# Layer 1's pairwise-interaction product moved to split float32r operands, with the drain of the transposed z tiles shared between ScalarE and VectorE

A Trainium2 kernel in raw Bass, reviewed for correctness before it was run.

## The reference

~~~python
import numpy as np
import jax
import jax.numpy as jnp
def _softmax(x, axis=-1):
    return jax.nn.softmax(x, axis=axis)
def _gelu(x):
    return jax.nn.gelu(x, approximate=True)
def _silu(x):
    return jax.nn.silu(x)
def _sigmoid(x):
    return jax.nn.sigmoid(x)
def _layernorm(x, axis=-1, eps=1e-05):
    m = jnp.mean(x, axis=axis, keepdims=True)
    v = jnp.var(x, axis=axis, keepdims=True)
    return (x - m) / jnp.sqrt(v + eps)
def _scatter_add(tgt, idx, src, axis=0):
    return tgt.at[idx].add(src)
def _segment_sum(src, seg, n):
    return jax.ops.segment_sum(src, seg, n)
kernel_name = 'mk_dlrm_tower_d1_rec_r8_5eaf27'
def setup_inputs(seed: int=0):
    np.random.seed(seed)
    _w = jnp.asarray
    def _rec_inputs():
        import jax
        import jax.numpy as jnp
        _tk = jax.random.key(seed)
        ids = jnp.stack([jax.random.randint(jax.random.fold_in(_tk, 200 + f), (2048,), 0, v, jnp.int32) for f, v in enumerate([125000, 1000, 1000, 12500, 12500, 1000, 1250, 1000, 1000, 1250, 1000, 1000, 12500, 12500, 1250, 1250, 1000, 1250, 12500, 12500, 1000, 1250, 1250, 1250, 1250, 12500])], axis=1)
        tbl_0 = 0.05 * jax.random.normal(jax.random.fold_in(_tk, 500 + 0), (125000, 128), jnp.float32)
        tbl_1 = 0.05 * jax.random.normal(jax.random.fold_in(_tk, 500 + 1), (1000, 128), jnp.float32)
        tbl_2 = 0.05 * jax.random.normal(jax.random.fold_in(_tk, 500 + 2), (1000, 128), jnp.float32)
        tbl_3 = 0.05 * jax.random.normal(jax.random.fold_in(_tk, 500 + 3), (12500, 128), jnp.float32)
        tbl_4 = 0.05 * jax.random.normal(jax.random.fold_in(_tk, 500 + 4), (12500, 128), jnp.float32)
        tbl_5 = 0.05 * jax.random.normal(jax.random.fold_in(_tk, 500 + 5), (1000, 128), jnp.float32)
        tbl_6 = 0.05 * jax.random.normal(jax.random.fold_in(_tk, 500 + 6), (1250, 128), jnp.float32)
        tbl_7 = 0.05 * jax.random.normal(jax.random.fold_in(_tk, 500 + 7), (1000, 128), jnp.float32)
        tbl_8 = 0.05 * jax.random.normal(jax.random.fold_in(_tk, 500 + 8), (1000, 128), jnp.float32)
        tbl_9 = 0.05 * jax.random.normal(jax.random.fold_in(_tk, 500 + 9), (1250, 128), jnp.float32)
        tbl_10 = 0.05 * jax.random.normal(jax.random.fold_in(_tk, 500 + 10), (1000, 128), jnp.float32)
        tbl_11 = 0.05 * jax.random.normal(jax.random.fold_in(_tk, 500 + 11), (1000, 128), jnp.float32)
        tbl_12 = 0.05 * jax.random.normal(jax.random.fold_in(_tk, 500 + 12), (12500, 128), jnp.float32)
        tbl_13 = 0.05 * jax.random.normal(jax.random.fold_in(_tk, 500 + 13), (12500, 128), jnp.float32)
        tbl_14 = 0.05 * jax.random.normal(jax.random.fold_in(_tk, 500 + 14), (1250, 128), jnp.float32)
        tbl_15 = 0.05 * jax.random.normal(jax.random.fold_in(_tk, 500 + 15), (1250, 128), jnp.float32)
        tbl_16 = 0.05 * jax.random.normal(jax.random.fold_in(_tk, 500 + 16), (1000, 128), jnp.float32)
        tbl_17 = 0.05 * jax.random.normal(jax.random.fold_in(_tk, 500 + 17), (1250, 128), jnp.float32)
        tbl_18 = 0.05 * jax.random.normal(jax.random.fold_in(_tk, 500 + 18), (12500, 128), jnp.float32)
        tbl_19 = 0.05 * jax.random.normal(jax.random.fold_in(_tk, 500 + 19), (12500, 128), jnp.float32)
        tbl_20 = 0.05 * jax.random.normal(jax.random.fold_in(_tk, 500 + 20), (1000, 128), jnp.float32)
        tbl_21 = 0.05 * jax.random.normal(jax.random.fold_in(_tk, 500 + 21), (1250, 128), jnp.float32)
        tbl_22 = 0.05 * jax.random.normal(jax.random.fold_in(_tk, 500 + 22), (1250, 128), jnp.float32)
        tbl_23 = 0.05 * jax.random.normal(jax.random.fold_in(_tk, 500 + 23), (1250, 128), jnp.float32)
        tbl_24 = 0.05 * jax.random.normal(jax.random.fold_in(_tk, 500 + 24), (1250, 128), jnp.float32)
        tbl_25 = 0.05 * jax.random.normal(jax.random.fold_in(_tk, 500 + 25), (12500, 128), jnp.float32)
        _rk = jax.random.fold_in(_tk, 7)
        r_dense_x = -0.000514642 + 1.00011 * jax.random.normal(jax.random.fold_in(_rk, 101), (2048, 128), jnp.float32)
        W_top1 = 0.0456912 * jax.random.normal(jax.random.fold_in(_tk, 801), (479, 512), jnp.float32)
        W_top2 = 0.0441942 * jax.random.normal(jax.random.fold_in(_tk, 802), (512, 256), jnp.float32)
        W_top3 = 0.0625 * jax.random.normal(jax.random.fold_in(_tk, 803), (256, 1), jnp.float32)
        b_top1 = jnp.zeros((512,), jnp.float32)
        b_top2 = jnp.zeros((256,), jnp.float32)
        return (r_dense_x, ids, tbl_0, tbl_1, tbl_2, tbl_3, tbl_4, tbl_5, tbl_6, tbl_7, tbl_8, tbl_9, tbl_10, tbl_11, tbl_12, tbl_13, tbl_14, tbl_15, tbl_16, tbl_17, tbl_18, tbl_19, tbl_20, tbl_21, tbl_22, tbl_23, tbl_24, tbl_25, W_top1, b_top1, W_top2, b_top2, W_top3)
    r_dense_x, ids, tbl_0, tbl_1, tbl_2, tbl_3, tbl_4, tbl_5, tbl_6, tbl_7, tbl_8, tbl_9, tbl_10, tbl_11, tbl_12, tbl_13, tbl_14, tbl_15, tbl_16, tbl_17, tbl_18, tbl_19, tbl_20, tbl_21, tbl_22, tbl_23, tbl_24, tbl_25, W_top1, b_top1, W_top2, b_top2, W_top3 = _rec_inputs()
    def _L0_rec_setup():
        import jax, jax.numpy as jnp
        import numpy as np
        F = 26
        D = 128
        B = 2048
        _TRIU_I, _TRIU_J = np.triu_indices(F + 1, k=1)
        _TRIU_I = jnp.asarray(_TRIU_I)
        _TRIU_J = jnp.asarray(_TRIU_J)
        key = jax.random.key(seed)
        k1, k2 = jax.random.split(key)
        sparse_x = jax.random.normal(k1, (B, F, D), dtype=jnp.float32)
        dense_x = jax.random.normal(k2, (B, D), dtype=jnp.float32)
        return {'sparse_x': sparse_x, 'dense_x': dense_x}
    _L0_rec_all = _L0_rec_setup()
    _L0_rec_in = {k: v for k, v in _L0_rec_all.items() if k in ()}
    del _L0_rec_all
    return {'r_dense_x': r_dense_x, 'ids': ids, 'tbl_0': tbl_0, 'tbl_1': tbl_1, 'tbl_2': tbl_2, 'tbl_3': tbl_3, 'tbl_4': tbl_4, 'tbl_5': tbl_5, 'tbl_6': tbl_6, 'tbl_7': tbl_7, 'tbl_8': tbl_8, 'tbl_9': tbl_9, 'tbl_10': tbl_10, 'tbl_11': tbl_11, 'tbl_12': tbl_12, 'tbl_13': tbl_13, 'tbl_14': tbl_14, 'tbl_15': tbl_15, 'tbl_16': tbl_16, 'tbl_17': tbl_17, 'tbl_18': tbl_18, 'tbl_19': tbl_19, 'tbl_20': tbl_20, 'tbl_21': tbl_21, 'tbl_22': tbl_22, 'tbl_23': tbl_23, 'tbl_24': tbl_24, 'tbl_25': tbl_25, 'W_top1': W_top1, 'b_top1': b_top1, 'W_top2': W_top2, 'b_top2': b_top2, 'W_top3': W_top3}
def reference(r_dense_x, ids, tbl_0, tbl_1, tbl_2, tbl_3, tbl_4, tbl_5, tbl_6, tbl_7, tbl_8, tbl_9, tbl_10, tbl_11, tbl_12, tbl_13, tbl_14, tbl_15, tbl_16, tbl_17, tbl_18, tbl_19, tbl_20, tbl_21, tbl_22, tbl_23, tbl_24, tbl_25, W_top1, b_top1, W_top2, b_top2, W_top3):
    import jax
    import jax.numpy as jnp
    def _L0_rec_ref(sparse_x, dense_x):
        import jax, jax.numpy as jnp
        import numpy as np
        F = 26
        D = 128
        B = 2048
        _TRIU_I, _TRIU_J = np.triu_indices(F + 1, k=1)
        _TRIU_I = jnp.asarray(_TRIU_I)
        _TRIU_J = jnp.asarray(_TRIU_J)
        combined = jnp.concatenate([sparse_x, dense_x[:, None, :]], axis=1)
        interact = jnp.einsum('bfd,bgd->bfg', combined, combined)
        return interact[:, _TRIU_I, _TRIU_J]
    e = jnp.stack([tbl_0[ids[:, 0]], tbl_1[ids[:, 1]], tbl_2[ids[:, 2]], tbl_3[ids[:, 3]], tbl_4[ids[:, 4]], tbl_5[ids[:, 5]], tbl_6[ids[:, 6]], tbl_7[ids[:, 7]], tbl_8[ids[:, 8]], tbl_9[ids[:, 9]], tbl_10[ids[:, 10]], tbl_11[ids[:, 11]], tbl_12[ids[:, 12]], tbl_13[ids[:, 13]], tbl_14[ids[:, 14]], tbl_15[ids[:, 15]], tbl_16[ids[:, 16]], tbl_17[ids[:, 17]], tbl_18[ids[:, 18]], tbl_19[ids[:, 19]], tbl_20[ids[:, 20]], tbl_21[ids[:, 21]], tbl_22[ids[:, 22]], tbl_23[ids[:, 23]], tbl_24[ids[:, 24]], tbl_25[ids[:, 25]]], axis=1)
    z = _L0_rec_ref(e, r_dense_x)
    z = z.reshape(z.shape[0], -1)
    h = jnp.concatenate([z, r_dense_x], axis=1)
    h = jnp.maximum(h @ W_top1 + b_top1, 0.0)
    h = jnp.maximum(h @ W_top2 + b_top2, 0.0)
    y = h @ W_top3
    return y
_drawn_inputs = setup_inputs
def setup_inputs(seed=0):
    import zlib
    import numpy as np
    out = dict(_drawn_inputs(seed))
    spreads = {'b_top1': (0.0, 0.1), 'b_top2': (0.0, 0.1)}
    factors = {}
    for name, (base, spread) in spreads.items():
        noise = np.random.default_rng([zlib.crc32(name.encode()), seed]).standard_normal(out[name].shape)
        drawn = base * np.exp(spread * noise) if base else spread * noise
        out[name] = jnp.asarray(drawn.astype(out[name].dtype))
    for name, factor in factors.items():
        out[name] = (out[name] * factor).astype(out[name].dtype)
    return out
~~~

## The kernel before

This version passed the check below.

~~~python
import concourse.bass as bass
from concourse import mybir
from contextlib import ExitStack
def dlrm_tower(nc, dense, ids, tables, w1, b1, w2, b2, w3, out):
    fp32, f32r = mybir.dt.float32, mybir.dt.float32r
    fp16, i32 = mybir.dt.float16, mybir.dt.int32
    ALU = mybir.AluOpType
    ACT = mybir.ActivationFunctionType
    P = 128
    B, D = dense.shape
    NF = len(tables)
    F = NF + 1
    FP = 32
    TILES = B // P
    SUPER = TILES // 2
    SB = 2 * P
    N1, N2 = w1.shape[1], w2.shape[1]
    PAIRS = F * (F - 1) // 2
    ZC = 3
    ZK = PAIRS // ZC
    QUADS = P // 4
    LOOKUPS = [[1, 2], [5, 7], [8], [10]]
    ONEHOT = [f for group in LOOKUPS for f in group]
    GROUPS = [[0, 3, 6, 9], [12, 13, 14, 15], [16, 17, 18, 19], [20, 21, 22, 23], [4, 11], [24, 25, NF]]
    SLOTS = [f for group in GROUPS for f in group]
    GATHERED = [f for f in SLOTS if f != NF]
    DENSE_SLOT = SLOTS.index(NF)
    NG, NO = len(GATHERED), len(ONEHOT)
    ROWS = tables[ONEHOT[0]].shape[0]
    CH = 8
    RP = ROWS // CH
    NL = len(LOOKUPS)
    AT = [sum(len(x) for x in LOOKUPS[:g]) for g in range(NL)]
    HOTS = 3
    GP = 8
    QG = QUADS // GP
    assert QG * 4 * F <= 512
    assert sorted(ONEHOT + SLOTS) == list(range(F)) and all(tables[f].shape[0] == ROWS for f in ONEHOT)
    def numbered(start, names):
        return {name: ((start + n) % 2, (start + n) // 2 + 1) for n, name in enumerate(names)}
    ID = [("ids", g) for g in range(NL)]
    ROWT = [[("rows", t, g) for g in range(len(GROUPS))] for t in range(2)]
    ORDER = ROWT[0][:3] + [("z", 1)] + ROWT[0][3:] + ID + [("z", 0)] + ROWT[1]
    AHEAD = ID
    PER = len(ORDER)
    BEFORE = numbered(0, AHEAD)
    first_order = [x for x in ORDER if x != ("z", 1)]
    last_order = [x for x in ORDER if x not in AHEAD + [("z", 0)]] + [("z", 0)]
    n1 = len(AHEAD) + len(first_order)
    FIRST = numbered(len(AHEAD), first_order)
    STEADY = numbered(n1, ORDER)
    LAST = numbered(n1 + PER * (SUPER - 2), last_order)
    AFTER = numbered(n1 + PER * (SUPER - 2) + len(last_order), [("z", 1)])
    assert PER % 2 == 0
    WHOLE = slice(0, SB)
    TILE = [slice(0, P), slice(P, SB)]
    def fill_of(s, name):
        if isinstance(s, int):
            if s < 0:
                return BEFORE[name]
            if s == 0:
                return FIRST[name]
            if s == SUPER - 1:
                return LAST[name]
            if s == SUPER:
                return AFTER[name]
        bank, count = STEADY[name]
        return bank, (s - 1) * (PER // 2) + count
    ctx = ExitStack()
    with ctx:
        def sb(name, shape, dt):
            return ctx.enter_context(nc.sbuf_tensor(name, shape, dt))
        def pb(name, shape, dt):
            return ctx.enter_context(nc.psum_tensor(name, shape, dt))
        def sem(name):
            return ctx.enter_context(nc.semaphore(name))
        gather_ids = sb("gather_ids", [P, 2, NF], i32)
        ids_rows = sb("ids_rows", [P, SB], fp16)
        minus_row = sb("minus_row", [P, 1], fp32)
        ident = sb("ident", [P, P], fp32)
        ident16 = sb("ident16", [P, P], fp16)
        table_hi = sb("table_hi", [RP, NO, CH, D], f32r)
        table_lo = sb("table_lo", [RP, NO, CH, D], f32r)
        ids_all = sb("ids_all", [P, NL, 2, SB], fp16)
        onehot = sb("onehot", [RP, HOTS, CH, SB], f32r)
        rows = sb("rows", [P, 2, NG + 1, D], fp32)
        features = sb("features", [P, 2, SB, FP], fp32)
        table_raw = features[0:RP, 1].rearrange("p c f -> p (c f)")[:, 0:NO * CH * D].rearrange("p (o k d) -> p o k d", o=NO, k=CH)
        raw_words = features[:, 0].rearrange("p c f -> p (c f)")
        ids_raw = raw_words[:, 0:TILES * NF].bitcast(i32).rearrange("p (t f) -> p t f", t=TILES)
        ids_half = raw_words[:, TILES * NF:TILES * NF + SB // 2].bitcast(fp16).rearrange("p (t k) -> p t k", t=2)[:, :, 0:SUPER * NO]
        denseT = sb("denseT", [P, 2, SB], fp32)
        grams = sb("grams", [P, F, QUADS], fp32)
        gramsT = sb("gramsT", [P, F, FP], fp32)
        z = sb("z", [P, 2, PAIRS], fp32)
        zT = sb("zT", [ZK, ZC, SB], fp32)
        h1 = sb("h1", [P, N1 // P, SB], fp32)
        h2 = sb("h2", [P, N2 // P, SB], fp32)
        y = sb("y", [P, TILES], fp32)
        w1z = sb("w1z", [ZK, ZC, N1], fp32)
        w1d = sb("w1d", [P, N1], fp32)
        w2_sb = sb("w2_sb", [P, N1 // P, N2], fp32)
        w3_sb = sb("w3_sb", [P, N2 // P], fp32)
        b1_sb = sb("b1_sb", [P, N1 // P], fp32)
        b2_sb = sb("b2_sb", [P, N2 // P], fp32)
        fillp = [pb(f"fillp{i}", [P, 512], fp32) for i in range(2)]
        lookp = pb("lookp", [P, 512], fp32)
        gramp = [pb(f"gramp{i}", [P, 512], fp32) for i in range(3)]
        mlpp = pb("mlpp", [P, 2, 512], fp32)
        idsp = mlpp[0:SUPER * NO, 0, 0:P].bitcast(fp16)
        ids_loaded = sem("ids_loaded")
        gather_ids_loaded = [sem(f"gather_ids_loaded{i}") for i in range(2)]
        table_loaded = [sem(f"table_loaded{k}") for k in range(NO)]
        weights_loaded = sem("weights_loaded")
        rows_gathered = [sem(f"rows_gathered{i}") for i in range(2)]
        dense_loaded = [sem(f"dense_loaded{i}") for i in range(2)]
        gather_begun = sem("gather_begun")
        out_stored = sem("out_stored")
        zeroed = sem("zeroed")
        ids_rows_zeroed = sem("ids_rows_zeroed")
        ident_made = sem("ident_made")
        ident16_made = sem("ident16_made")
        ids_cast = sem("ids_cast")
        ids_transposed = sem("ids_transposed")
        ids_ready = sem("ids_ready")
        hi_ready = sem("hi_ready")
        lo_ready = sem("lo_ready")
        pads_zeroed = sem("pads_zeroed")
        onehot_built = sem("onehot_built")
        looked_up = sem("looked_up")
        lookup_drained = sem("lookup_drained")
        rows_numbered = sem("rows_numbered")
        bank_filled = [sem(f"bank_filled{i}") for i in range(2)]
        bank_drained = [sem(f"bank_drained{i}") for i in range(2)]
        gram_filled = sem("gram_filled")
        gram_drained = sem("gram_drained")
        gram_turned = sem("gram_turned")
        z_packed = sem("z_packed")
        h1_filled = sem("h1_filled")
        h1_ready = sem("h1_ready")
        h2_filled = sem("h2_filled")
        h2_ready = sem("h2_ready")
        y_filled = sem("y_filled")
        y_ready = sem("y_ready")
        block = ctx.enter_context(nc.Block())
        def wait_filled(eng, s, name):
            bank, count = fill_of(s, name)
            eng.wait_ge(bank_filled[bank], count)
            return bank
        def wait_drained(eng, s, name):
            bank, count = fill_of(s, name)
            eng.wait_ge(bank_drained[bank], count)
        def run_of(fs):
            return slice(fs[0], fs[-1] + 1, fs[1] - fs[0] if len(fs) > 1 else 1)
        dense_v = dense.rearrange("(p t) d -> p t d", t=TILES)
        @block.sync
        def _(sp):
            ids_v = ids.rearrange("(p t) f -> p t f", t=TILES)
            def load_ids(t, tile):
                sp.dma_start(gather_ids[:, t, :], ids_v[:, tile, :]).then_inc(gather_ids_loaded[t], 16)
            load_ids(0, 0)
            sp.dma_start(ids_raw[:, :, :], ids_v).then_inc(ids_loaded, 16)
            load_ids(1, 1)
            def load_dense(t, tile):
                sp.dma_start(rows[:, t, DENSE_SLOT, :], dense_v[:, tile, :]).then_inc(dense_loaded[t], 16)
            for k, f in enumerate(ONEHOT):
                sp.dma_start(table_raw[:, k], tables[f].rearrange("(p k) d -> p k d", k=CH)).then_inc(table_loaded[k], 16)
                if k < 2:
                    load_dense(k, k)
            sp.dma_start(w1z[:, :, :], w1[0:PAIRS, :].rearrange("(c p) n -> p c n", c=ZC)).then_inc(weights_loaded, 16)
            sp.dma_start(w1d[:, :], w1[PAIRS:PAIRS + D, :]).then_inc(weights_loaded, 16)
            sp.dma_start(w2_sb[:, :, :], w2.rearrange("(c p) n -> p c n", p=P)).then_inc(weights_loaded, 16)
            sp.dma_start(w3_sb[:, :], w3.rearrange("(c p) o -> p (c o)", p=P),
                         allow_slow_non_contiguous=True).then_inc(weights_loaded, 16)
            sp.dma_start(b1_sb[:, :], b1.rearrange("(c p) -> p c", p=P),
                         allow_slow_non_contiguous=True).then_inc(weights_loaded, 16)
            sp.dma_start(b2_sb[:, :], b2.rearrange("(c p) -> p c", p=P),
                         allow_slow_non_contiguous=True).then_inc(weights_loaded, 16)
            with sp.Fori(1, SUPER) as s:
                for t in range(2):
                    wait_drained(sp, s - 1, ROWT[t][-1])
                    load_ids(t, bass.ds(s * 2 + t, 1))
                    load_dense(t, bass.ds(s * 2 + t, 1))
            sp.wait_ge(y_ready, SUPER)
            sp.dma_start(out.rearrange("(p t) o -> p (t o)", t=TILES), y[:, :]).then_inc(out_stored, 16)
            sp.wait_ge(out_stored, 16)
        WEIGHTS = 6 * 16
        @block.gpsimd
        def _(pool):
            pool.memset(ids_rows[:, :].bitcast(fp32), 0.0).then_inc(ids_rows_zeroed, 1)
            pool.wait_ge(zeroed, 1)
            pool.affine_select(out=ident[:, :], in_=ident[:, :], compare_op=ALU.not_equal, fill=1.0,
                               base=0, pattern=[[-1, P]], channel_multiplier=1).then_inc(ident_made, 1)
            pool.iota(minus_row[:, :], [[0, 1]], base=0, channel_multiplier=-CH,
                      allow_small_or_imprecise_dtypes=True).then_inc(rows_numbered, 1)
            def gather(t, s):
                pool.wait_ge(gather_ids_loaded[t], (s + 1) * 16)
                pool.sem_inc(gather_begun, 1)
                for f in GATHERED:
                    pool.indirect_dma_start(
                        rows[:, t, SLOTS.index(f), :], None, tables[f],
                        bass.IndirectOffsetOnAxis(ap=gather_ids[:, t, f:f + 1], axis=0)).then_inc(rows_gathered[t], 16)
            for t in range(2):
                gather(t, 0)
            with pool.Fori(1, SUPER) as s:
                for t in range(2):
                    wait_drained(pool, s - 1, ROWT[t][-1])
                    gather(t, s)
        @block.tensor
        def _(pe):
            def open_fill(s, name):
                bank, count = fill_of(s, name)
                if not isinstance(count, int) or count > 1:
                    pe.wait_ge(bank_drained[bank], count - 1)
                return bank
            def ids_fill(it, s, g):
                bank = open_fill(it, ("ids", g))
                for j in range(len(LOOKUPS[g])):
                    row = ident16[:, bass.ds(s * NO + AT[g] + j, 1)].to_broadcast([P, P])
                    last = pe.matmul(fillp[bank][:, j * SB:(j + 1) * SB], row, ids_rows[:, :], start=True, stop=True)
                last.then_inc(bank_filled[bank], 1)
            def lookup_half(s, g, j, half):
                k = AT[g] + j
                if half == 0:
                    pe.wait_ge(onehot_built, s * NO + k + 1)
                    if isinstance(s, int) and s == 0:
                        pe.wait_ge(hi_ready, k + 1)
                elif isinstance(s, int) and s == 0:
                    pe.wait_ge(lo_ready, k + 1)
                if j == 0 and half == 0 and not (isinstance(s, int) and s == 0 and g == 0):
                    pe.wait_ge(lookup_drained, s * NL + g)
                table = (table_hi, table_lo)[half]
                for c in range(CH):
                    last = pe.matmul(lookp[:, j * SB:(j + 1) * SB], table[:, k, c, :], onehot[:, k % HOTS, c, :],
                                     start=(half == 0 and c == 0), stop=(half == 1 and c == CH - 1))
                if half == 1:
                    last.then_inc(looked_up, 1)
            def lookup(s, g):
                for j in range(len(LOOKUPS[g])):
                    for half in range(2):
                        lookup_half(s, g, j, half)
            def rows_fill(s, t, g):
                bank = open_fill(s, ("rows", t, g))
                if g == 0:
                    pe.wait_ge(rows_gathered[t], (s + 1) * (16 * NG))
                if g == len(GROUPS) - 1:
                    pe.wait_ge(dense_loaded[t], (s + 1) * 16)
                slot = sum(len(x) for x in GROUPS[:g])
                for j in range(len(GROUPS[g])):
                    last = pe.transpose(fillp[bank][:, j * D:(j + 1) * D], rows[:, t, slot + j, :], ident[:, :])
                last.then_inc(bank_filled[bank], 1)
            def z_fill(it, s, t):
                bank = open_fill(it, ("z", t))
                pe.wait_ge(z_packed, s * 2 + t + 1)
                for c in range(ZC):
                    last = pe.transpose(fillp[bank][0:ZK, c * P:(c + 1) * P], z[:, t, c * ZK:(c + 1) * ZK], ident[:, :])
                last.then_inc(bank_filled[bank], 1)
            def gram(s, parity, t):
                for name in ROWT[t][-2:]:
                    wait_drained(pe, s, name)
                pe.wait_ge(lookup_drained, s * NL + NL)
                for g in range(GP):
                    if g >= 3:
                        pe.wait_ge(gram_drained, (s * 2 + t) * GP + g - 2)
                    elif g == 0 and not (isinstance(s, int) and s == 0 and t == 0):
                        pe.wait_ge(gram_drained, (s * 2 + t) * GP)
                    for q in range(QG):
                        at = t * P + 4 * (g * QG + q)
                        quad = features[:, parity, at:at + 4, :]
                        last = pe.matmul(gramp[g % 3][:, q * 4 * F:(q + 1) * 4 * F],
                                         quad.rearrange("d j f -> d (j f)"), quad[:, :, 0:F], start=True, stop=True)
                    last.then_inc(gram_filled, 1)
            def units(n, cols=WHOLE):
                return mlpp[:, n // 2, n % 2 * SB + cols.start:n % 2 * SB + cols.stop]
            def layer1_dense(parity, half):
                for n in (2 * half, 2 * half + 1):
                    pe.matmul(units(n), w1d[:, n * P:(n + 1) * P], denseT[:, parity, :],
                              start=(n % 2 == 0), stop=False, skip_group_check=True)
            def layer1(it, n, cols=WHOLE, last_z=1):
                if n == 0:
                    wait_drained(pe, it, ("z", last_z))
                for c in range(ZC):
                    last = pe.matmul(units(n, cols), w1z[:, c, n * P:(n + 1) * P], zT[:, c, cols],
                                     start=False, stop=(c == ZC - 1), skip_group_check=True)
                if n % 2 == 1 and last_z == 1:
                    last.then_inc(h1_filled, 1)
            def layer2(u, n):
                if n == 0:
                    pe.wait_ge(h1_ready, u * 2 + 2)
                for c in range(N1 // P):
                    last = pe.matmul(units(n), w2_sb[:, c, n * P:(n + 1) * P], h1[:, c, :],
                                     start=(c == 0), stop=(c == N1 // P - 1))
                if n == 1:
                    last.then_inc(h2_filled, 1)
            def layer3(u):
                pe.wait_ge(h2_ready, u + 1)
                for t in range(2):
                    for c in range(N2 // P):
                        last = pe.matmul(mlpp[:, 1, t:t + 1], h2[:, c, t * P:(t + 1) * P], w3_sb[:, c:c + 1],
                                         start=(c == 0), stop=(c == N2 // P - 1))
                last.then_inc(y_filled, 1)
            def next_layer1(u):
                pe.wait_ge(y_ready, u + 1)
            def superblock(s, parity):
                mlp = not (isinstance(s, int) and s == 0)
                ahead = not (isinstance(s, int) and s == SUPER - 1)
                rows_fill(s, 0, 0)
                rows_fill(s, 0, 1)
                if mlp:
                    layer1_dense(1 - parity, 0)
                rows_fill(s, 0, 2)
                if mlp:
                    layer1_dense(1 - parity, 1)
                    z_fill(s, s - 1, 1)
                rows_fill(s, 0, 3)
                rows_fill(s, 0, 4)
                if mlp:
                    layer1(s, 0)
                rows_fill(s, 0, 5)
                if mlp:
                    layer1(s, 1)
                    layer1(s, 2)
                if ahead:
                    ids_fill(s, s + 1, 0)
                if mlp:
                    layer1(s, 3)
                if ahead:
                    ids_fill(s, s + 1, 1)
                gram(s, parity, 0)
                if not ahead:
                    rows_fill(s, 1, 0)
                    rows_fill(s, 1, 1)
                    layer2(s - 1, 0)
                    rows_fill(s, 1, 2)
                    rows_fill(s, 1, 3)
                    layer2(s - 1, 1)
                    rows_fill(s, 1, 4)
                    rows_fill(s, 1, 5)
                    z_fill(s, s, 0)
                    layer3(s - 1)
                    gram(s, parity, 1)
                    next_layer1(s - 1)
                    layer1_dense(parity, 0)
                    layer1_dense(parity, 1)
                    for n in range(N1 // P):
                        layer1(s, n, TILE[0], 0)
                    z_fill(SUPER, s, 1)
                    for n in range(N1 // P):
                        layer1(SUPER, n, TILE[1], 1)
                    layer2(s, 0)
                    layer2(s, 1)
                    layer3(s)
                    return
                lookup(s + 1, 0)
                if mlp:
                    layer2(s - 1, 0)
                ids_fill(s, s + 1, 2)
                ids_fill(s, s + 1, 3)
                if mlp:
                    layer2(s - 1, 1)
                z_fill(s, s, 0)
                lookup(s + 1, 1)
                rows_fill(s, 1, 0)
                rows_fill(s, 1, 1)
                lookup_half(s + 1, 2, 0, 0)
                rows_fill(s, 1, 2)
                rows_fill(s, 1, 3)
                lookup_half(s + 1, 2, 0, 1)
                rows_fill(s, 1, 4)
                rows_fill(s, 1, 5)
                if mlp:
                    layer3(s - 1)
                gram(s, parity, 1)
                if mlp:
                    next_layer1(s - 1)
                lookup(s + 1, 3)
            pe.wait_ge(ident16_made, 1)
            pe.wait_ge(ids_cast, 1)
            for t in range(2):
                last = pe.transpose(idsp[:, t * P:(t + 1) * P], ids_half[:, t, :], ident16[:, :])
            last.then_inc(ids_transposed, 1)
            pe.wait_ge(ids_ready, 1)
            pe.wait_ge(ident_made, 1)
            for g in range(NL):
                ids_fill(-1, 0, g)
            for g in range(NL):
                lookup(0, g)
            pe.wait_ge(pads_zeroed, 2)
            superblock(0, 0)
            pe.wait_ge(weights_loaded, WEIGHTS)
            with pe.Fori(0, SUPER // 2 - 1) as i:
                superblock(i * 2 + 1, 1)
                superblock(i * 2 + 2, 0)
            superblock(SUPER - 1, 1)
        @block.scalar
        def _(act):
            def copy(o, i):
                return act.activation(o, i, ACT.Copy)
            def drain_rows(s, parity, t, g):
                bank = wait_filled(act, s, ("rows", t, g))
                dst = features[:, parity, t * P:(t + 1) * P, :].rearrange("d (q j) f -> d f j q", j=4)
                src = fillp[bank][:, :].rearrange("d (f j q) -> d f j q", j=4, q=QUADS)
                fs = GROUPS[g]
                if NF in fs:
                    copy(dst[:, run_of(fs)], src[:, 0:len(fs)])
                    at = fs.index(NF) * P
                    last = copy(denseT[:, parity, t * P:(t + 1) * P], fillp[bank][:, at:at + P])
                else:
                    last = copy(dst[:, run_of(fs)], src[:, 0:len(fs)])
                last.then_inc(bank_drained[bank], 1)
            def drain_gram(s, t, g):
                act.wait_ge(gram_filled, s * (2 * GP) + GP * t + g + 1)
                for j in range(4):
                    src = gramp[g % 3][32 * j:32 * j + 32, 0:QG * 4 * F].rearrange("f (q c) -> f c q", q=QG)
                    last = copy(grams[32 * j:32 * j + 32, :, g * QG:(g + 1) * QG], src[:, j * F:(j + 1) * F])
                last.then_inc(gram_drained, 1)
            def drain_ids(it, g):
                bank = wait_filled(act, it, ("ids", g))
                n = len(LOOKUPS[g]) * SB
                act.activation(ids_all[:, g].rearrange("p j c -> p (j c)")[:, 0:n], fillp[bank][:, 0:n], ACT.Identity,
                               bias=minus_row[:, :]).then_inc(bank_drained[bank], 1)
            def drain_lookup(s, parity, g):
                act.wait_ge(looked_up, s * NO + AT[g] + len(LOOKUPS[g]))
                dst = features[:, parity, :, :].rearrange("d c f -> d f c")[:, run_of(LOOKUPS[g])]
                n = len(LOOKUPS[g])
                copy(dst, lookp[:, 0:n * SB].rearrange("d (f c) -> d f c", f=n)).then_inc(lookup_drained, 1)
            def drain_z(it, t):
                bank = wait_filled(act, it, ("z", t))
                copy(zT[:, :, t * P:(t + 1) * P],
                     fillp[bank][0:ZK, 0:ZC * P].rearrange("k (c n) -> k c n", c=ZC)).then_inc(bank_drained[bank], 1)
            def relu1(u, half):
                act.wait_ge(h1_filled, u * 2 + half + 1)
                for n in (2 * half, 2 * half + 1):
                    last = act.activation(h1[:, n, :], mlpp[:, half, n % 2 * SB:(n % 2 + 1) * SB],
                                          ACT.Relu, bias=b1_sb[:, n:n + 1])
                last.then_inc(h1_ready, 1)
            def relu2(u):
                act.wait_ge(h2_filled, u + 1)
                for n in range(N2 // P):
                    last = act.activation(h2[:, n, :], mlpp[:, 0, n * SB:(n + 1) * SB],
                                          ACT.Relu, bias=b2_sb[:, n:n + 1])
                last.then_inc(h2_ready, 1)
            def drain_grams(s, t):
                if not (isinstance(s, int) and s == 0 and t == 0):
                    act.wait_ge(gram_turned, s * 2 + t)
                for g in range(GP):
                    drain_gram(s, t, g)
            def superblock(s, parity):
                mlp = not (isinstance(s, int) and s == 0)
                ahead = not (isinstance(s, int) and s == SUPER - 1)
                for g in range(3):
                    drain_rows(s, parity, 0, g)
                if mlp:
                    drain_z(s, 1)
                for g in (3, 4, 5):
                    drain_rows(s, parity, 0, g)
                if mlp:
                    relu1(s - 1, 0)
                if ahead:
                    drain_ids(s, 0)
                if mlp:
                    relu1(s - 1, 1)
                if ahead:
                    drain_ids(s, 1)
                drain_grams(s, 0)
                if not ahead:
                    for g in range(4):
                        drain_rows(s, parity, 1, g)
                    relu2(s - 1)
                    drain_rows(s, parity, 1, 4)
                    drain_rows(s, parity, 1, 5)
                    drain_z(s, 0)
                    drain_grams(s, 1)
                    return
                drain_lookup(s + 1, 1 - parity, 0)
                drain_ids(s, 2)
                drain_ids(s, 3)
                if mlp:
                    relu2(s - 1)
                drain_z(s, 0)
                drain_lookup(s + 1, 1 - parity, 1)
                for g in range(len(GROUPS)):
                    drain_rows(s, parity, 1, g)
                drain_lookup(s + 1, 1 - parity, 2)
                drain_grams(s, 1)
                if ahead:
                    drain_lookup(s + 1, 1 - parity, 3)
            act.wait_ge(rows_numbered, 1)
            act.wait_ge(ids_transposed, 1)
            act.wait_ge(ids_rows_zeroed, 1)
            copy(ids_rows[0:SUPER * NO, :].rearrange("k (t q j) -> k t j q", j=4, q=QUADS),
                 idsp.rearrange("k (t j q) -> k t j q", j=4, q=QUADS)).then_inc(ids_ready, 1)
            for k in range(NO):
                if k in AT:
                    drain_ids(-1, AT.index(k))
                act.wait_ge(table_loaded[k], 16)
                copy(table_hi[:, k], table_raw[:, k]).then_inc(hi_ready, 1)
            for g in range(NL):
                drain_lookup(0, 0, g)
            act.wait_ge(lo_ready, NO)
            superblock(0, 0)
            with act.Fori(0, SUPER // 2 - 1) as i:
                superblock(i * 2 + 1, 1)
                superblock(i * 2 + 2, 0)
            superblock(SUPER - 1, 1)
            drain_z(SUPER, 1)
            relu1(SUPER - 1, 0)
            relu1(SUPER - 1, 1)
            relu2(SUPER - 1)
        @block.vector
        def _(dve):
            def build(it, s, k):
                g = max(x for x in range(NL) if AT[x] <= k)
                j = k - AT[g]
                if j == 0:
                    wait_drained(dve, it, ("ids", g))
                if k >= HOTS:
                    dve.wait_ge(looked_up, s * NO + k - HOTS + 1)
                elif k == 0 and not (isinstance(s, int) and s == 0):
                    dve.wait_ge(looked_up, s * NO)
                for c in range(CH):
                    last = dve.tensor_scalar(onehot[:, k % HOTS, c, :], ids_all[0:RP, g, j, :],
                                             float(c), None, ALU.is_equal)
                last.then_inc(onehot_built, 1)
            def pack(s, t):
                dve.wait_ge(gram_drained, (s * 2 + t + 1) * GP)
                if not (isinstance(s, int) and s == 0 and t == 0):
                    dve.wait_ge(z_packed, s * 2 + t)
                dve.transpose(gramsT[:, :, :].rearrange("p g f -> p (g f)"),
                              grams[:, :, :].rearrange("p g q -> p (g q)")).then_inc(gram_turned, 1)
                dve.wait_ge(gram_turned, s * 2 + t + 1)
                if not (isinstance(s, int) and s == 0):
                    wait_filled(dve, s - 1 if t == 0 else s, ("z", t))
                at = 0
                for i in range(F - 1):
                    n = F - 1 - i
                    last = dve.tensor_copy(z[:, t, at:at + n], gramsT[:, i, i + 1:F])
                    at += n
                last.then_inc(z_packed, 1)
            def y_copy(u):
                dve.wait_ge(y_filled, u + 1)
                dve.tensor_copy(y[:, bass.ds(u * 2, 2)], mlpp[:, 1, 0:2]).then_inc(y_ready, 1)
            def superblock(s):
                mlp = not (isinstance(s, int) and s == 0)
                ahead = not (isinstance(s, int) and s == SUPER - 1)
                if ahead:
                    for k in range(3):
                        build(s, s + 1, k)
                pack(s, 0)
                if ahead:
                    for k in (3, 4, 5):
                        build(s, s + 1, k)
                if mlp:
                    y_copy(s - 1)
                pack(s, 1)
            dve.memset(ident[:, :], 0.0).then_inc(zeroed, 1)
            dve.wait_ge(ident_made, 1)
            dve.tensor_copy(ident16[:, :], ident[:, :]).then_inc(ident16_made, 1)
            dve.wait_ge(ident16_made, 1)
            dve.wait_ge(ids_loaded, 16)
            for k, f in enumerate(ONEHOT):
                last = dve.tensor_copy(ids_half[:, :, k::NO], ids_raw[:, :, f].rearrange("p (s t) -> p t s", t=2))
            last.then_inc(ids_cast, 1)
            def split(k):
                dve.wait_ge(hi_ready, k + 1)
                dve.tensor_tensor(table_lo[:, k], table_raw[:, k], table_hi[:, k], ALU.subtract).then_inc(lo_ready, 1)
            for k in range(NO):
                split(k)
                build(-1, 0, k)
            dve.memset(features[:, 0, :, F:FP], 0.0).then_inc(pads_zeroed, 1)
            dve.wait_ge(lo_ready, NO)
            dve.memset(features[:, 1, :, F:FP], 0.0).then_inc(pads_zeroed, 1)
            superblock(0)
            with dve.Fori(0, SUPER // 2 - 1) as i:
                superblock(i * 2 + 1)
                superblock(i * 2 + 2)
            superblock(SUPER - 1)
            y_copy(SUPER - 1)
_TABLES = [f"tbl_{i}" for i in range(26)]
_INS = ["r_dense_x", "ids"] + _TABLES + ["W_top1", "b_top1", "W_top2", "b_top2", "W_top3"]
def kernel(**inputs):
    import numpy as _np
    import concourse.bacc as _bacc
    from concourse import mybir as _mybir
    from concourse.bass_utils import run_bass_kernel_spmd as _run
    nc = _bacc.Bacc("TRN2", target_bir_lowering=False, num_devices=1)
    arrays, args = {}, {}
    for name in _INS:
        a = _np.ascontiguousarray(inputs[name])
        arrays[f"in_{name}"] = a
        args[name] = nc.dram_tensor(f"in_{name}", a.shape, _mybir.dt.from_np(a.dtype), kind="ExternalInput").ap()
    out = nc.dram_tensor("out_y", (arrays["in_r_dense_x"].shape[0], 1), _mybir.dt.float32, kind="ExternalOutput").ap()
    dlrm_tower(nc, args["r_dense_x"], args["ids"], [args[n] for n in _TABLES],
               args["W_top1"], args["b_top1"], args["W_top2"], args["b_top2"], args["W_top3"], out)
    r = _run(nc, [arrays], core_ids=[0])
    return r.results[0]["out_y"]
~~~

## The change

The 351 interaction features enter layer 1 as three float32r products per chunk (hi·hi, hi·lo, lo·hi) instead of one fp32 product, keeping close to fp32 accuracy. `W_top1`'s interaction rows are loaded into spare words of `features[:, 1]` and split once into `w1z_hi` and `w1z_lo`. Each transposed z tile is rounded by ScalarE into `zT_hi`, and VectorE subtracts that from PSUM into `zT_lo` and releases the bank. In the last superblock layer 1 runs once over all 256 columns rather than tile by tile.

~~~diff
--- before.py
+++ after.py
@@ -51,10 +51,8 @@
     STEADY = numbered(n1, ORDER)
     LAST = numbered(n1 + PER * (SUPER - 2), last_order)
     AFTER = numbered(n1 + PER * (SUPER - 2) + len(last_order), [("z", 1)])
     assert PER % 2 == 0
-    WHOLE = slice(0, SB)
-    TILE = [slice(0, P), slice(P, SB)]
     def fill_of(s, name):
         if isinstance(s, int):
             if s < 0:
                 return BEFORE[name]
@@ -84,21 +82,25 @@
         ids_all = sb("ids_all", [P, NL, 2, SB], fp16)
         onehot = sb("onehot", [RP, HOTS, CH, SB], f32r)
         rows = sb("rows", [P, 2, NG + 1, D], fp32)
         features = sb("features", [P, 2, SB, FP], fp32)
-        table_raw = features[0:RP, 1].rearrange("p c f -> p (c f)")[:, 0:NO * CH * D].rearrange("p (o k d) -> p o k d", o=NO, k=CH)
+        raw = features[:, 1].rearrange("p c f -> p (c f)")
+        table_raw = raw[0:RP, 0:NO * CH * D].rearrange("p (o k d) -> p o k d", o=NO, k=CH)
+        w1z_raw = raw[0:ZK, NO * CH * D:NO * CH * D + ZC * N1].rearrange("p (c n) -> p c n", c=ZC)
         raw_words = features[:, 0].rearrange("p c f -> p (c f)")
         ids_raw = raw_words[:, 0:TILES * NF].bitcast(i32).rearrange("p (t f) -> p t f", t=TILES)
         ids_half = raw_words[:, TILES * NF:TILES * NF + SB // 2].bitcast(fp16).rearrange("p (t k) -> p t k", t=2)[:, :, 0:SUPER * NO]
         denseT = sb("denseT", [P, 2, SB], fp32)
         grams = sb("grams", [P, F, QUADS], fp32)
         gramsT = sb("gramsT", [P, F, FP], fp32)
         z = sb("z", [P, 2, PAIRS], fp32)
-        zT = sb("zT", [ZK, ZC, SB], fp32)
+        zT_hi = sb("zT_hi", [ZK, ZC, SB], f32r)
+        zT_lo = sb("zT_lo", [ZK, ZC, SB], f32r)
         h1 = sb("h1", [P, N1 // P, SB], fp32)
         h2 = sb("h2", [P, N2 // P, SB], fp32)
         y = sb("y", [P, TILES], fp32)
-        w1z = sb("w1z", [ZK, ZC, N1], fp32)
+        w1z_hi = sb("w1z_hi", [ZK, ZC, N1], f32r)
+        w1z_lo = sb("w1z_lo", [ZK, ZC, N1], f32r)
         w1d = sb("w1d", [P, N1], fp32)
         w2_sb = sb("w2_sb", [P, N1 // P, N2], fp32)
         w3_sb = sb("w3_sb", [P, N2 // P], fp32)
         b1_sb = sb("b1_sb", [P, N1 // P], fp32)
@@ -110,8 +112,9 @@
         idsp = mlpp[0:SUPER * NO, 0, 0:P].bitcast(fp16)
         ids_loaded = sem("ids_loaded")
         gather_ids_loaded = [sem(f"gather_ids_loaded{i}") for i in range(2)]
         table_loaded = [sem(f"table_loaded{k}") for k in range(NO)]
+        w1z_loaded = sem("w1z_loaded")
         weights_loaded = sem("weights_loaded")
         rows_gathered = [sem(f"rows_gathered{i}") for i in range(2)]
         dense_loaded = [sem(f"dense_loaded{i}") for i in range(2)]
         gather_begun = sem("gather_begun")
@@ -124,8 +127,11 @@
         ids_transposed = sem("ids_transposed")
         ids_ready = sem("ids_ready")
         hi_ready = sem("hi_ready")
         lo_ready = sem("lo_ready")
+        w1z_hi_ready = sem("w1z_hi_ready")
+        w1z_lo_ready = sem("w1z_lo_ready")
+        zT_hi_ready = sem("zT_hi_ready")
         pads_zeroed = sem("pads_zeroed")
         onehot_built = sem("onehot_built")
         looked_up = sem("looked_up")
         lookup_drained = sem("lookup_drained")
@@ -166,9 +172,9 @@
             for k, f in enumerate(ONEHOT):
                 sp.dma_start(table_raw[:, k], tables[f].rearrange("(p k) d -> p k d", k=CH)).then_inc(table_loaded[k], 16)
                 if k < 2:
                     load_dense(k, k)
-            sp.dma_start(w1z[:, :, :], w1[0:PAIRS, :].rearrange("(c p) n -> p c n", c=ZC)).then_inc(weights_loaded, 16)
+            sp.dma_start(w1z_raw, w1[0:PAIRS, :].rearrange("(c p) n -> p c n", c=ZC)).then_inc(w1z_loaded, 16)
             sp.dma_start(w1d[:, :], w1[PAIRS:PAIRS + D, :]).then_inc(weights_loaded, 16)
             sp.dma_start(w2_sb[:, :, :], w2.rearrange("(c p) n -> p c n", p=P)).then_inc(weights_loaded, 16)
             sp.dma_start(w3_sb[:, :], w3.rearrange("(c p) o -> p (c o)", p=P),
                          allow_slow_non_contiguous=True).then_inc(weights_loaded, 16)
@@ -183,9 +189,9 @@
                     load_dense(t, bass.ds(s * 2 + t, 1))
             sp.wait_ge(y_ready, SUPER)
             sp.dma_start(out.rearrange("(p t) o -> p (t o)", t=TILES), y[:, :]).then_inc(out_stored, 16)
             sp.wait_ge(out_stored, 16)
-        WEIGHTS = 6 * 16
+        WEIGHTS = 5 * 16
         @block.gpsimd
         def _(pool):
             pool.memset(ids_rows[:, :].bitcast(fp32), 0.0).then_inc(ids_rows_zeroed, 1)
             pool.wait_ge(zeroed, 1)
@@ -269,21 +275,22 @@
                         quad = features[:, parity, at:at + 4, :]
                         last = pe.matmul(gramp[g % 3][:, q * 4 * F:(q + 1) * 4 * F],
                                          quad.rearrange("d j f -> d (j f)"), quad[:, :, 0:F], start=True, stop=True)
                     last.then_inc(gram_filled, 1)
-            def units(n, cols=WHOLE):
-                return mlpp[:, n // 2, n % 2 * SB + cols.start:n % 2 * SB + cols.stop]
+            def units(n):
+                return mlpp[:, n // 2, n % 2 * SB:(n % 2 + 1) * SB]
             def layer1_dense(parity, half):
                 for n in (2 * half, 2 * half + 1):
                     pe.matmul(units(n), w1d[:, n * P:(n + 1) * P], denseT[:, parity, :],
                               start=(n % 2 == 0), stop=False, skip_group_check=True)
-            def layer1(it, n, cols=WHOLE, last_z=1):
+            def layer1(it, n):
                 if n == 0:
-                    wait_drained(pe, it, ("z", last_z))
+                    wait_drained(pe, it, ("z", 1))
                 for c in range(ZC):
-                    last = pe.matmul(units(n, cols), w1z[:, c, n * P:(n + 1) * P], zT[:, c, cols],
-                                     start=False, stop=(c == ZC - 1), skip_group_check=True)
-                if n % 2 == 1 and last_z == 1:
+                    for w, zT in ((w1z_hi, zT_hi), (w1z_hi, zT_lo), (w1z_lo, zT_hi)):
+                        last = pe.matmul(units(n), w[:, c, n * P:(n + 1) * P], zT[:, c, :],
+                                         start=False, stop=(c == ZC - 1 and w is w1z_lo), skip_group_check=True)
+                if n % 2 == 1:
                     last.then_inc(h1_filled, 1)
             def layer2(u, n):
                 if n == 0:
                     pe.wait_ge(h1_ready, u * 2 + 2)
@@ -341,13 +348,11 @@
                     gram(s, parity, 1)
                     next_layer1(s - 1)
                     layer1_dense(parity, 0)
                     layer1_dense(parity, 1)
-                    for n in range(N1 // P):
-                        layer1(s, n, TILE[0], 0)
                     z_fill(SUPER, s, 1)
                     for n in range(N1 // P):
-                        layer1(SUPER, n, TILE[1], 1)
+                        layer1(SUPER, n)
                     layer2(s, 0)
                     layer2(s, 1)
                     layer3(s)
                     return
@@ -386,8 +391,10 @@
             for g in range(NL):
                 lookup(0, g)
             pe.wait_ge(pads_zeroed, 2)
             superblock(0, 0)
+            pe.wait_ge(w1z_hi_ready, 1)
+            pe.wait_ge(w1z_lo_ready, 1)
             pe.wait_ge(weights_loaded, WEIGHTS)
             with pe.Fori(0, SUPER // 2 - 1) as i:
                 superblock(i * 2 + 1, 1)
                 superblock(i * 2 + 2, 0)
@@ -423,12 +430,12 @@
                 act.wait_ge(looked_up, s * NO + AT[g] + len(LOOKUPS[g]))
                 dst = features[:, parity, :, :].rearrange("d c f -> d f c")[:, run_of(LOOKUPS[g])]
                 n = len(LOOKUPS[g])
                 copy(dst, lookp[:, 0:n * SB].rearrange("d (f c) -> d f c", f=n)).then_inc(lookup_drained, 1)
-            def drain_z(it, t):
+            def high_z(it, t):
                 bank = wait_filled(act, it, ("z", t))
-                copy(zT[:, :, t * P:(t + 1) * P],
-                     fillp[bank][0:ZK, 0:ZC * P].rearrange("k (c n) -> k c n", c=ZC)).then_inc(bank_drained[bank], 1)
+                copy(zT_hi[:, :, t * P:(t + 1) * P],
+                     fillp[bank][0:ZK, 0:ZC * P].rearrange("k (c n) -> k c n", c=ZC)).then_inc(zT_hi_ready, 1)
             def relu1(u, half):
                 act.wait_ge(h1_filled, u * 2 + half + 1)
                 for n in (2 * half, 2 * half + 1):
                     last = act.activation(h1[:, n, :], mlpp[:, half, n % 2 * SB:(n % 2 + 1) * SB],
@@ -450,9 +457,9 @@
                 ahead = not (isinstance(s, int) and s == SUPER - 1)
                 for g in range(3):
                     drain_rows(s, parity, 0, g)
                 if mlp:
-                    drain_z(s, 1)
+                    high_z(s, 1)
                 for g in (3, 4, 5):
                     drain_rows(s, parity, 0, g)
                 if mlp:
                     relu1(s - 1, 0)
@@ -468,17 +475,17 @@
                         drain_rows(s, parity, 1, g)
                     relu2(s - 1)
                     drain_rows(s, parity, 1, 4)
                     drain_rows(s, parity, 1, 5)
-                    drain_z(s, 0)
+                    high_z(s, 0)
                     drain_grams(s, 1)
                     return
                 drain_lookup(s + 1, 1 - parity, 0)
                 drain_ids(s, 2)
                 drain_ids(s, 3)
                 if mlp:
                     relu2(s - 1)
-                drain_z(s, 0)
+                high_z(s, 0)
                 drain_lookup(s + 1, 1 - parity, 1)
                 for g in range(len(GROUPS)):
                     drain_rows(s, parity, 1, g)
                 drain_lookup(s + 1, 1 - parity, 2)
@@ -494,17 +501,20 @@
                 if k in AT:
                     drain_ids(-1, AT.index(k))
                 act.wait_ge(table_loaded[k], 16)
                 copy(table_hi[:, k], table_raw[:, k]).then_inc(hi_ready, 1)
+            act.wait_ge(w1z_loaded, 16)
+            copy(w1z_hi[:, :, :], w1z_raw).then_inc(w1z_hi_ready, 1)
             for g in range(NL):
                 drain_lookup(0, 0, g)
             act.wait_ge(lo_ready, NO)
+            act.wait_ge(w1z_lo_ready, 1)
             superblock(0, 0)
             with act.Fori(0, SUPER // 2 - 1) as i:
                 superblock(i * 2 + 1, 1)
                 superblock(i * 2 + 2, 0)
             superblock(SUPER - 1, 1)
-            drain_z(SUPER, 1)
+            high_z(SUPER, 1)
             relu1(SUPER - 1, 0)
             relu1(SUPER - 1, 1)
             relu2(SUPER - 1)
         @block.vector
@@ -536,21 +546,32 @@
                     n = F - 1 - i
                     last = dve.tensor_copy(z[:, t, at:at + n], gramsT[:, i, i + 1:F])
                     at += n
                 last.then_inc(z_packed, 1)
+            def low_z(it, n, t):
+                bank, _ = fill_of(it, ("z", t))
+                dve.wait_ge(zT_hi_ready, n)
+                dve.tensor_tensor(zT_lo[:, :, t * P:(t + 1) * P],
+                                  fillp[bank][0:ZK, 0:ZC * P].rearrange("k (c n) -> k c n", c=ZC),
+                                  zT_hi[:, :, t * P:(t + 1) * P], ALU.subtract).then_inc(bank_drained[bank], 1)
             def y_copy(u):
                 dve.wait_ge(y_filled, u + 1)
                 dve.tensor_copy(y[:, bass.ds(u * 2, 2)], mlpp[:, 1, 0:2]).then_inc(y_ready, 1)
             def superblock(s):
                 mlp = not (isinstance(s, int) and s == 0)
                 ahead = not (isinstance(s, int) and s == SUPER - 1)
+                if mlp:
+                    low_z(s, s * 2, 1)
                 if ahead:
                     for k in range(3):
                         build(s, s + 1, k)
                 pack(s, 0)
                 if ahead:
-                    for k in (3, 4, 5):
-                        build(s, s + 1, k)
+                    build(s, s + 1, 3)
+                    build(s, s + 1, 4)
+                low_z(s, s * 2 + 1, 0)
+                if ahead:
+                    build(s, s + 1, 5)
                 if mlp:
                     y_copy(s - 1)
                 pack(s, 1)
             dve.memset(ident[:, :], 0.0).then_inc(zeroed, 1)
@@ -567,15 +588,19 @@
             for k in range(NO):
                 split(k)
                 build(-1, 0, k)
             dve.memset(features[:, 0, :, F:FP], 0.0).then_inc(pads_zeroed, 1)
+            dve.wait_ge(w1z_hi_ready, 1)
+            dve.tensor_tensor(w1z_lo[:, :, :], w1z_raw, w1z_hi[:, :, :], ALU.subtract).then_inc(w1z_lo_ready, 1)
             dve.wait_ge(lo_ready, NO)
+            dve.wait_ge(w1z_lo_ready, 1)
             dve.memset(features[:, 1, :, F:FP], 0.0).then_inc(pads_zeroed, 1)
             superblock(0)
             with dve.Fori(0, SUPER // 2 - 1) as i:
                 superblock(i * 2 + 1)
                 superblock(i * 2 + 2)
             superblock(SUPER - 1)
+            low_z(SUPER, SUPER * 2, 1)
             y_copy(SUPER - 1)
 _TABLES = [f"tbl_{i}" for i in range(26)]
 _INS = ["r_dense_x", "ids"] + _TABLES + ["W_top1", "b_top1", "W_top2", "b_top2", "W_top3"]
 def kernel(**inputs):
~~~

## The check

The check is the build for the chip, then a run in the instruction-level simulator with its race detector on. The run must end, and the outputs must be finite and agree with the reference within bounds. The ways it can end:

A. it passes
B. a data race: two accesses to the same memory (SBUF, PSUM or DRAM) that nothing orders, a PSUM bank conflict among them
C. a semaphore race: a wait that different increments can meet, or an increment or clear that is not ordered with a wait and can change what the wait sees
D. deadlock or hang: instructions wait on each other for ever, whether the build finds the cycle, the simulator stops, or the run times out
E. NaN or inf turns up in an output or on the way
F. wrong values: finite, but they differ from the reference by more than the check allows
G. a read of memory that was never written or still holds another tile's data, or an access out of bounds
H. the build refuses the kernel: no space, an operand or instruction that the hardware rules do not allow, or a check of the builder such as low-precision accumulation
I. the chip stops the program with an error

## The review, before the run

**Fill banks, now released by two engines.** This is the place that deserves the least trust. `bank_drained` used to be incremented by ScalarE alone; VectorE now increments it for z fills.
- Fill n of a bank opens only after `pe.wait_ge(bank_drained[bank], count - 1)`.
- `high_z` waits `bank_filled`, `low_z` waits `zT_hi_ready`, and only `low_z` increments `bank_drained`.
- The increments of one bank therefore form a causal chain (drain n−1, fill n, drain n), whichever engine does each drain. No wait can be met by a different increment.
- ScalarE and VectorE read the same bank one after the other, and PE cannot refill it in between.

**`zT_hi_ready` counts.** ScalarE's order is `high_z(0,0)`=1, `high_z(1,1)`=2, `high_z(1,0)`=3. In general (s,1) is 2s and (s,0) is 2s+1. VectorE waits `s * 2` and `s * 2 + 1`, then `SUPER * 2` = 16 at the end. There are 8+8 increments, so the counts match.

**Reuse of `zT_hi` and `zT_lo`.**
- `high_z(s,0)` follows `z_fill(s,s,0)`, which PE issues after all of `layer1(s, …)`, so the old contents have been read.
- `layer1` waits only for z tile 1. VectorE's `low_z` for tile 0 is earlier in its own order, and it had waited for ScalarE's tile-0 copy. This also covers the last superblock, where the explicit z0 wait was removed.

**Deadlock.**
- `low_z(s, s*2, 1)` heads VectorE's superblock. It needs `z_fill(s, s-1, 1)`, which needs `pack(s-1,1)`, already done. PE and ScalarE work ahead of that fill needs no build of superblock s.
- `low_z(s, s*2+1, 0)` sits between builds 4 and 5. Its fill needs `pack(s,0)` and lookup group 0, and the `high_z(s,0)` that it waits for comes after `relu2(s-1)`; none of these needs build 5.
- Build 5 needs the third lookup, which PE issues after that z fill.
- Build 4 needs `drain_ids(s,2)` and two lookups, both ahead of the z fill.
- In the tail, `low_z(7,15,0)` precedes `y_copy(6)`, which `next_layer1` needs. `low_z(8,16,1)` precedes `y_copy(7)`. No cycle appears.

**Staging in `features[:, 1]`.**
- Tables take words 0..6143 and `w1z_raw` takes 6144..7679 of 8192, so they are disjoint.
- ScalarE waits `w1z_loaded` before reading. VectorE is ordered behind that through `w1z_hi_ready`.
- The pad memset waits `w1z_lo_ready`, and so does ScalarE before superblock 0 writes parity 1.
- At start-up, ScalarE's weight copy needs only a DMA. Build 5 waits for a lookup that needs `drain_lookup(0,0,0)`, which comes right after that copy.

**Weights.** Five DMAs remain on `weights_loaded`, matching `WEIGHTS = 5 * 16`. PE waits for both weight halves before the loop, and superblock 0 runs no layer 1.

**h1 counts.** Each superblock gives two `h1_filled` increments, the last included. The removed tile-0 pass gave none, so 16 in total match `relu1(7,1)`.

**Space.** Summing the tensors gives about 208,940 bytes per partition. The Trainium skill's SBUF page puts usable space near 208 KiB (212,992). About 4 KB remains, enough for alignment padding. PSUM stays at eight banks.

**Operands and PSUM flags.**
- Both matmul operands are f32r, written as f32r by a ScalarE copy or a VectorE subtract, as the lookup tables already are. K=117 and N=256 are close to the lookup's 125 and 256.
- `low_z` has one PSUM and one SBUF input, both starting at partition 0. That keeps the rule on the Trainium skill's PSUM page of at most one PSUM tensor input per VectorE instruction.
- `layer1_dense` opens each bank with one `start=True`. The f32r products then add with `start=False`, and no second start clears the bank before the ReLUs.

**Numerics.** Only lo·lo is dropped, which is second order in the rounding step. Every word read of `w1z_raw`, `zT_hi` and `zT_lo` has been written.

Chances: A 89%, B 2%, C 2%, D 2%, E 0.5%, F 1.5%, G 0.5%, H 2%, I 0.5%.

Forecast: A

## The result

The version passed the check.

## Why

The changed version passed, as the version before it had. No other variant was run, so every slip below is worked out from the code and was not run.

**Release of the z banks.** A z bank now has two readers and one releaser. ScalarE's `high_z` ends with `.then_inc(zT_hi_ready, 1)`. VectorE's `low_z` starts with `dve.wait_ge(zT_hi_ready, n)` and ends with `.then_inc(bank_drained[bank], 1)`. The two engines therefore read the bank one after the other, and PE's `pe.wait_ge(bank_drained[bank], count - 1)` holds the next fill until both are done. Had `high_z` kept the `bank_drained` increment, PE could have refilled the bank while VectorE was still subtracting.

Two engines increment one semaphore, but fill n opens only after drain n−1. The increments of a bank are thus one chain, and no wait can be met by the wrong one.

**Counts.** `zT_hi_ready` reaches 2s at tile 1 of the previous superblock and 2s+1 at tile 0 of superblock s. VectorE waits for `s * 2`, `s * 2 + 1` and finally `SUPER * 2`, which is 16. ScalarE makes exactly 16 increments.

**Position in VectorE's order.**
- `low_z(s, s * 2, 1)` has to come before build 0. Build 0 waits for `("ids", 0)` to be drained. PE issues that fill after `layer1(s, 0)`, which waits for the release that `low_z` gives. With `low_z` behind the builds the engines would wait for each other (not run).
- In every superblock but the last, `low_z(s, s * 2 + 1, 0)` has to come before `pack(s, 1)`. That pack needs the second gram, the gram needs the tile-1 row fills, and those reuse the z bank (not run). In the last superblock the tile-1 row fills come before the z fill, so this reason does not apply there.

**The z0 wait that is gone.** Before the last layer 1, of the two z drains PE waits only for `("z", 1)`. VectorE runs `low_z(SUPER - 1, …, 0)` before `low_z(SUPER, SUPER * 2, 1)`, so the later release covers `zT_lo` of tile 0. It covers `zT_hi` too, because the earlier `low_z` had waited for ScalarE's copy.

**Staging.** The tables fill words 0 to 6143 of `features[:, 1]` and the weights fill 6144 to 7679 of 8192. VectorE's pad memset and ScalarE's first writes to parity 1 both follow a wait on `w1z_lo_ready`. ScalarE's `act.wait_ge(w1z_lo_ready, 1)` states an order that already holds through other waits: its drains in superblock 0 wait for PE, PE enters that superblock after `pe.wait_ge(pads_zeroed, 2)`, and VectorE gives the second `pads_zeroed` increment after its own wait on `w1z_lo_ready`. Without VectorE's `dve.wait_ge(w1z_lo_ready, 1)`, no wait would hold VectorE's pad memset behind the completed subtract (not run).

**Space.** The tensors sum to 208,940 bytes per partition. A separate staging tensor would add 6,144 and bring the sum to 215,084, above the 212,992 that the review takes as usable.

**Numerics.** Three of the four products are kept, and the lookup already split its tables, one operand of its product, in the same way. The pass shows that the result lies within the bounds. It does not show by how much, nor whether the two cross products are needed.

## On a chip

A simulator pass leaves open whether the chip's float32r products, added with fp32 ones into the same PSUM words, give the same accuracy; nothing shown settles this. The order in which ScalarE and VectorE read a z bank rests on `zT_hi_ready` in the code and not on timing.

## The review in hindsight

The forecast was right. The step that decided it was following `bank_drained` after its z increments moved to VectorE: "The increments of one bank therefore form a causal chain". It then matched `zT_hi_ready` at 2s, 2s+1 and 16 to the three kinds of wait. The check on the removed z0 wait was also sound, since it found the replacement order in VectorE's own sequence.

The deadlock part finds no cycle, but it does not say where the positions are forced. In particular, `low_z(s, s * 2, 1)` must stand before build 0, because the ids fills sit behind `layer1` in PE's order.

The numerics were closed with "second order in the rounding step" and no size was worked out. The pass supports the conclusion without measuring the margin.

## What to carry to other kernels

When the release of a shared buffer moves from one engine to another, check that the releaser waits for every other reader. Check also that each fill still waits for the drain before it, so that increments from two engines stay in one order. Then find the new instruction's place in its engine's queue: it must stand before any wait whose producer needs that release. Where raw data is staged in a buffer used later, give each later writer of those bytes a wait on the last read.
